# A change to a kernel

A Trainium2 kernel in raw Bass. Each change is traced through the code before it is run; then its result is given, and at the end why.

## The inputs

From the reference program:

~~~python
kernel_name = 'mk_gnn_resnorm_d2_gnn_r8_96c75d'
~~~

The reference program's inputs, by name, type and shape:

~~~text
x: float32 [12500, 64]
src: int32 [412500]
dst: int32 [412500]
edge_attr_2: float32 [412500, 2]
edge_attr_64: float32 [412500, 64]
L1_gnn_flux_Wh: float32 [3, 64, 64]
L1_gnn_flux_bh: float32 [3, 64]
L1_gnn_flux_Wo: float32 [64, 128]
L1_gnn_flux_bo: float32 [128]
L1_gnn_flux_ln_w: float32 [128]
L1_gnn_flux_ln_b: float32 [128]
L1_gnn_a_Wh: float32 [3, 64, 64]
L1_gnn_a_bh: float32 [3, 64]
L1_gnn_a_Wo: float32 [64, 64]
L1_gnn_a_bo: float32 [64]
L1_gnn_a_ln_w: float32 [64]
L1_gnn_a_ln_b: float32 [64]
~~~

## The kernel

This version passes the check below. Parts that the changes do not touch are left out, as marked.

~~~python
from contextlib import ExitStack, contextmanager
import concourse.bass as bass
import concourse.mybir as mybir
F32 = mybir.dt.float32
BF16 = mybir.dt.bfloat16
I32 = mybir.dt.int32
U8 = mybir.dt.uint8
FP8 = mybir.dt.float8e4
ALU = mybir.AluOpType
ACT = mybir.ActivationFunctionType
AX = mybir.AxisListType.X
P = 128
N = 12500
E = 412500
# ... lines 15 to 35 left out
QUAD = 4
# ... lines 37 to 50 left out
HE = 1024
TL = HE // P
HS = -(-E // HE)
SUB = HE // 2
SUBS = 2 * HS
# ... lines 56 to 60 left out
RB = 8
W5, SC = 5 * C + 2, 2 * C + 2
# ... lines 63 to 67 left out
PARTS = GC // GB
# ... lines 69 to 77 left out
DONE = (HS - RB - (HS - RB) % RB - DONE_LAG * RB) // RB
DONE_PEEL = RB + (HS - RB) % RB + DONE_LAG * RB
HG = JG // 2
BLK2 = BLK + SLOTS + 8
J0 = 2 * DONE
JL = J - J0
assert 0 < DONE < PAIRS - 1 and JL > 1 and HS - RB > DONE_PEEL
CLEARS = 101
LONE_AT = (HS - 1) % RB
LONE_FIRST = LONE_AT + RB
LONES = (HS - LONE_FIRST + RB - 1) // RB
LONE_QUEUES = 8
PEEL = DONE_PEEL + 2 * RB
ACT_FROM, ACT_TURNS, ACT_AHEAD = DONE_PEEL + RB, 14, 19
# ... lines 92 to 98 stand in the diff
Z = T * C // CLEARS
class Chunk:
    def __init__(self, r, place, ring=NB, twice=0):
        self.r, self.place, self.ring, self.twice = r, place, ring, twice
        self.c = r * ring + place
        self.b, self.b2 = place % ring, place % 2
        self.turn = r + place // ring
        self.turn2 = r * (ring // 2) + place // 2
        self.turn4 = r * (ring // 4) + place // 4
        self.fifth = r * (ring // 5) + place // 5
    def before(self):
        return Chunk(self.r, self.place - 1, self.ring)
    def back(self, k):
        return Chunk(self.r, self.place - k, self.ring, self.twice)
def chunks(eng, body, total=CH, ring=NB, more=0):
    peel = ring + (total - ring) % ring + more * ring
    for c in range(peel):
        body(Chunk(0, c, ring))
    with eng.Fori(0, (total - peel) // ring) as r:
        for j in range(ring):
            body(Chunk(r, peel + j, ring))
def double_turns(eng, body, total, peel):
    assert (total - peel) % (2 * RB) == 0
    for c in range(peel):
        body(Chunk(0, c, RB))
    with eng.Fori(0, (total - peel) // (2 * RB)) as r:
        for j in range(2 * RB):
            body(Chunk(2 * r, peel + j, RB, r))
def early(h, n):
    return isinstance(h.c, int) and h.c < n
# ... lines 129 to 137 left out
class Chain:
    def __init__(self, eng, sem):
        self.eng, self.sem, self.base, self.n = eng, sem, 0, 0
    def link(self, ins):
        self.n += 1
        ins.then_inc(self.sem, 1)
        self.eng.wait_ge(self.sem, self.base + self.n)
    def at(self, base):
        self.base, self.n = base, 0
def build_program(nc, x, src, dst, nvec, fWh, fbh, fWo, fbo, flw, flb, aWh, abh, aWo, abo, alw, alb, out):
    scratch = lambda name, shape, dt=F32: nc.dram_tensor(name, shape, dt).ap()
# ... lines 149 to 154 left out
    T4 = scratch("table", (NP, ROW))
# ... lines 156 to 158 left out
    A = scratch("adjacency", (DP * P, WROW), U8)
    DST = scratch("dst_padded", (EP + BLK2,))
    SRC2 = scratch("src_split", (EP, 2), BF16)
    T5 = scratch("node_table", (NP, W5))
# ... lines 163 to 165 left out
    BASE = scratch("bases", (RR * ER // SUB,), I32)
    BASE_F = scratch("bases_f", (RR * ER // SUB,))
    ACC = scratch("node_sums", (NP, SC))
    LONE = scratch("lone_rows_at", (LONES + ACT_LONES, P), I32)
    top = ExitStack()
    with top:
        sb = lambda name, shape, dt=F32: top.enter_context(nc.sbuf_tensor(name, shape, dt))
        ident = sb("ident", [P, P])
        eps_col = sb("eps_col", [P, 1])
        end_idx = sb("end_idx", [P, J], I32)
        start_idx = sb("start_idx", [P, J], I32)
# ... lines 177 to 179 left out
        beyond = sb("beyond", [P, 1], I32)
        ones = sb("ones", [P, P])
        held = ExitStack()
        src_at = held.enter_context(nc.sbuf_tensor("src_at", [P, 2 * HQ, GC], I32))
        near_at = held.enter_context(nc.sbuf_tensor("near_at", [P, HQ, 2 * GC], BF16))
        slot_at = held.enter_context(nc.sbuf_tensor("slot_at", [P, J], I32))
        picked = held.enter_context(nc.sbuf_tensor("picked", [P, PICKS, 2, SLOTS, 2], BF16))
        with ExitStack() as ctx:
# ... lines 188 to 192 left out
            wide_src, dst_f = work_buf[:, 0:NEAR + T].bitcast(I32), nv_buf[:, 0:T]
# ... lines 194 to 199 left out
        with nc.If(general == 0):
            nc.all_engine_barrier()
            with semaphores(nc) as ahead_sem, nc.sbuf_tensor("edge_et", [P, RB, 4, TL], F32) as et:
                et_in = [ahead_sem(f"edge_et_in{b}") for b in range(2)]
                with ExitStack() as ctx:
                    x_parts = [ctx.enter_context(nc.sbuf_tensor(f"x_parts{i}", [P, J, 3 * C], BF16)) for i in range(2)]
                    values = ctx.enter_context(nc.sbuf_tensor("values", [P, 2 * J, DUO], BF16))
                    win = ctx.enter_context(nc.sbuf_tensor("win", [P, 2, 2, J, P], U8))
# ... lines 208 to 211 left out
                edge_pass(nc, src, LONE, T5, X1, Y3, ET, et, et_in, NEAR16, BASE, BASE_F, ACC, ident, eps_col, aWh, abh, aWo, abo, cnt, alw, alb, out)
            nc.all_engine_barrier()
        held.close()
        with nc.Else():
            nc.all_engine_barrier()
            with ExitStack() as ctx:
                sb = lambda name, shape, dt=F32: ctx.enter_context(nc.sbuf_tensor(name, shape, dt))
                src_sb = sb("src_sb", [P, T], I32)
                keep = sb("keep", [P, T])
                first_dst = sb("first_dst", [P, 1], I32)
                lead_idx = sb("lead_idx", [P, 1], I32)
# ... lines 223 to 228 left out
                for layer, table in ((1, x), (2, X), (3, X)):
                    gcn_pass(nc, f"l{layer}", table, src_sb, keep, S, run_end)
# ... lines 231 to 242 left out
def prepare(nc, src, dst, DST, wide_src, dst_f, src_in, dst_written, ident, eps_col, ones, node_ramp, rises, row_key):
    with semaphores(nc) as sem_, ExitStack() as ctx:
        sem = lambda name: sem_(f"prep_{name}")
        sb = lambda name, shape, dt=F32: ctx.enter_context(nc.sbuf_tensor(f"prep_{name}", shape, dt))
        dst_i = sb("dst_i", [P, T], I32)
# ... lines 248 to 255 left out
        def bring_in(eng, own, e, signal, padded, count):
            rows = e[0:(P - 1) * T].rearrange("(p t) -> p t", p=P - 1)
            eng.dma_start(own[0:96, :], rows[0:96, :]).then_inc(signal, 16)
            eng.wait_ge(padded, count)
            eng.dma_start(own[96:P - 1, :], rows[96:P - 1, :]).then_inc(signal, 16)
            eng.dma_start(own[P - 1:P, 0:E_LAST], e[(P - 1) * T:E].rearrange("(p t) -> p t", p=1)).then_inc(signal, 16)
# ... lines 262 to 318 left out
        sb = lambda name, shape, dt=F32: ctx.enter_context(nc.sbuf_tensor(f"all_{name}", shape, dt))
# ... lines 320 to 385 left out
def find_nodes(nc, x, src, dst, nvec, XP, DST, SRC2, ET, NEAR16, BASE, BASE_F, work_buf, nv_buf, wide_src, src_in, dst_written,
               src_f, node_ramp, rises, row_key, ident, ones, cnt, has, rcnt, end_idx, start_idx, beyond, src_at, near_at, slot_at, picked):
    with semaphores(nc) as sem_, ExitStack() as ctx:
        sem = lambda name: sem_(f"find_{name}")
        sb = lambda name, shape, dt=F32: ctx.enter_context(nc.sbuf_tensor(f"find_{name}", shape, dt))
# ... lines 391 to 409 left out
        base, base_i, after, gap = sb("base", [RR, 8]), sb("base_i", [RR, 8], I32), sb("after", [RR, 2], I32), sb("gap", [RR, 8])
# ... lines 411 to 437 left out
        lanes_ready, placed = sem("lanes_ready"), sem("placed")
# ... lines 439 to 480 left out
        def _(pe):
# ... lines 482 to 490 left out
            for k in range(NG):
# ... lines 492 to 496 left out
                mm.then_inc(placed, 1)
# ... lines 498 to 517 left out
        def _(act):
            def load(k):
# ... lines 520 to 523 left out
                for to, e in ((e_dst[:, b, :], dst), (e_src[:, b, :], src)):
                    rows = e[0:(RR - 1) * ER].rearrange("(r t) -> r t", t=ER)
                    act.dma_start(to[0:96, :], rows[0:96, cols]).then_inc(e_in[b], 16)
                    act.dma_start(to[96:RR - 1, :], rows[96:RR - 1, cols]).then_inc(e_in[b], 16)
# ... lines 528 to 542 left out
            for k in range(4):
# ... lines 544 to 546 left out
                for g in range(8):
# ... lines 548 to 550 left out
                    to = work[:, b, :, f * TL + 4 * u:f * TL + 4 * u + 4]
                    if f == 0:
                        to = to.bitcast(I32)
                    act.activation(to, edge_ps[turn % 2][:, :, :].rearrange("p t r -> p r t"), ACT.Copy).then_inc(e_taken, 1)
# ... lines 555 to 568 left out
        def _(sp):
# ... lines 570 to 593 left out
            for t in range(2 * HQ):
                at_edge = sp.value_load(first_at[0:1, t:t + 1], min_val=0, max_val=E - SPAN)
                for to, e in ((src_at, src), (span_dst.rearrange("p (t c) -> p t c", c=GC), dst)):
                    sp.dma_start(to[:, t, :], e[bass.ds(at_edge, SPAN)].rearrange("(p c) -> p c", c=GC)).then_inc(spans_in, 16)
        @block.vector
        def _(dve):
# ... lines 600 to 692 left out
            for g in range(NG):
# ... lines 694 to 700 left out
                dve.wait_ge(placed, g + 1)
# ... lines 702 to 754 left out
def gather_rows(pool, XP, src_at, rows, used, fetched, before, ahead=None):
    ring = len(fetched)
    for b in range(BLKS):
# ... lines 758 to 760 left out
        if before + b >= ring:
            pool.wait_ge(used, before + b - ring + 1)
        for e in range(2 * GB):
            i, at = (m * 2 * GB + e) // GC, (m * 2 * GB + e) % GC
            pool.indirect_dma_start(rows[:, b % ring, e, :], None, XP.rearrange("p (j c) -> (p j) c", c=3 * C),
                                    bass.IndirectOffsetOnAxis(ap=src_at[:, 2 * k + i, at:at + 1], axis=0))\
                .then_inc(fetched[b % ring], 16)
def first_layer(nc, SRC2, A, XP, XP2, parts, rcnt, cnt, ident, src_at, near_at, slot_at, picked, values, win):
    now, new = parts
    with semaphores(nc) as sem_, ExitStack() as ctx:
        sem = lambda name: sem_(f"one_{name}")
        sb = lambda name, shape, dt=F32: ctx.enter_context(nc.sbuf_tensor(f"one_{name}", shape, dt))
# ... lines 773 to 780 left out
        rows = sb("rows", [P, 2, 2 * GB, 3 * C], BF16)
        sel = sb("sel", [P, 2, GB, P, 2], BF16)
        count = [ctx.enter_context(nc.psum_tensor(f"one_count{s}", [P, 2, 512], F32)) for s in range(2)]
# ... lines 784 to 788 left out
        listed, hot_ready, counted, taken, issued, storing = (
            sem(n) for n in ("listed", "hot_ready", "counted", "taken", "issued", "storing"))
# ... lines 791 to 813 left out
        def _(sp):
            def store(h):
                sp.wait_ge(taken, (h.c + 1) * QUADS)
                sp.sem_inc(storing, 1)
                sp.dma_start(A[bass.ds(h.c * P, P), :],
                             win[:, h.b, :, :, :].rearrange("p h j n -> p (h j n)")).then_inc(stored[h.b], 16)
            def table(h):
                sp.wait_ge(made, h.c + 1)
                sp.sem_inc(storing, 1)
                sp.dma_start(XP2[:, bass.ds((h.c + HQ) * 6 * C, 6 * C)],
                             new[:, bass.ds((h.c + HQ) * 2, 2), :].rearrange("p j c -> p (j c)")).then_inc(tabled, 16)
            def step(h):
                if not early(h, 2):
                    store(h.back(2))
                if not early(h, 3):
                    table(h.back(3))
# ... lines 830 to 840 left out
        def _(dve):
# ... lines 842 to 866 left out
            def trim(h):
                om.at(h.c)
                own = picked[:, h.place % PICKS, :, :, 0]
                if not early(h, PICKED):
                    dve.wait_ge(slots_in[h.place % PICKS], 32 * (h.fifth + (h.place % PICKS >= PICKED)))
# ... lines 872 to 874 left out
            def step(h, more=True):
                dve.wait_ge(slots_ready, h.c + 1)
                for k in range(BLOCKS):
                    if k == 1 and more:
                        trim(h.back(-1))
                    if not early(h, 1) or k >= HOTS:
                        dve.wait_ge(counted, h.c * QUADS + (k - HOTS + 1) * (NBK // QUAD))
                    ns = slice(k * NBK, (k + 1) * NBK)
                    ids = lambda i, n: slot[:, h.b2, i, ns].rearrange("p (g n) -> p g n", n=DUO).unsqueeze(2)\
                        .broadcast_to([P, NBK // DUO, n, DUO])
                    ramp = lambda lo, n: values[:, lo:lo + n, :].unsqueeze(1).broadcast_to([P, NBK // DUO, n, DUO])
                    dve.tensor_tensor(low[:, k % HOTS, :, :, :], ramp(1, P), ids(0, P), ALU.is_equal)
                    dve.tensor_tensor(high[:, k % HOTS, :, :, :], ramp(0, 2 * J), ids(1, 2 * J), ALU.is_equal)\
                        .then_inc(hot_ready, 1)
                    if k == 4 and not early(h, 2):
                        finish(h.back(2))
                    if k == 2 and not early(h, 1):
                        pick(dve, h.back(1), sel, values, near_at, used, sel_ready, 0)
                    if k == 6 and h.place % PARTS == 0 and not early(h, 1):
                        edge_finish(h)
# ... lines 895 to 900 left out
        def _(pe):
# ... lines 902 to 914 left out
            def step(h, more=True):
                for s in range(QUADS):
# ... lines 917 to 922 left out
                    for i in range(QUAD):
                        k, g = s // (NBK // QUAD) % HOTS, s % (NBK // QUAD)
                        to = count[s % 2][:, i // 2, (i % 2) * 2 * J:(i % 2 + 1) * 2 * J]
# ... lines 926 to 952 left out
        def _(act):
# ... lines 954 to 963 left out
            def step(h, more=True):
                if not early(h, 2):
                    act.wait_ge(stored[h.b], 16 * h.turn)
                    act.wait_ge(summed, h.c - 1)
                for s in range(QUADS):
                    act.wait_ge(counted, h.c * QUADS + s + 1)
                    act.sem_inc(issued, 1)
                    to = win[:, h.b, :, :, s * QUAD:(s + 1) * QUAD].bitcast(FP8).rearrange("p h j (b n) -> p (h j) b n", b=2)
                    act.activation(to, count[s % 2][:, :, 0:4 * J].rearrange("p b (n v) -> p v b n", n=2),
                                   ACT.Copy, saturate=True).then_inc(taken, 1)
                    if s == 5 and more:
                        list_slots(h.back(-1))
# ... lines 976 to 985 left out
def edge_sums(pe, b, sel, rows, edge_acc, sel_ready, fetched, edge_made, used, layer):
    m, ring = b.place % PARTS, len(fetched)
    pe.wait_ge(fetched[b.place % ring], 16 * 2 * GB * (layer * BLKS // ring + (b.turn2 if ring == 2 else b.fifth) + 1))
# ... lines 989 to 1002 left out
class Item:
    def __init__(self, h, edge):
        assert h.ring == 2 * PARTS
        place = h.place + h.place // PARTS - edge
        self.n = h.r * (2 * PARTS + 2) + place
        self.slot, self.b2 = place % RN, place % 2
        self.turn = h.r * ((2 * PARTS + 2) // RN) + place // RN
# ... lines 1010 to 1019 left out
def later_layers(nc, A, XP2, XP3, parts, rcnt, src_at, near_at, values, win, x, T5, X1, Y3, eps_col, ident,
                 fWh, fbh, fWo, fbo, flw, flb, aWh, alw, alb, ET, et, et_in):
    with semaphores(nc) as sem_, ExitStack() as ctx:
        sem = lambda name: sem_(f"two_{name}")
        sb = lambda name, shape, dt=F32: ctx.enter_context(nc.sbuf_tensor(f"two_{name}", shape, dt))
        xw, rest = sb("xw", [P, 2, C]), sb("rest", [P, 2, C])
        xp = sb("xp", [P, 2, 3, C], BF16)
        rows = sb("rows", [P, PARTS, 2 * GB, 3 * C], BF16)
# ... lines 1028 to 1045 left out
        flux_ps = [ctx.enter_context(nc.psum_tensor(f"two_flux{i}", [P, 2, 2 * P], F32))[:, 0, :].rearrange("p (j c) -> p j c", j=2)
# ... lines 1047 to 1050 left out
        issued, summed, order, made, storing = (sem(n) for n in ("issued", "summed", "order", "made", "storing"))
# ... lines 1052 to 1055 left out
        sems = {k: sem(k) for k in names.split()}
# ... lines 1057 to 1078 left out
            def step(h):
                act.wait_ge(made, h.c + 1)
                act.sem_inc(issued, 1)
                pair = pair_of(h, 0) + HQ
                act.dma_start(XP3[:, bass.ds(pair * 6 * C, 6 * C)],
                              parts[0][:, bass.ds(pair * 2, 2), :].rearrange("p j c -> p (j c)")).then_inc(tabled, 16)
                if early(h, 3) and not early(h, 2):
                    set_up()
# ... lines 1087 to 1117 left out
        def _(sp):
# ... lines 1119 to 1124 left out
            def bring_x(it):
                if from_item(it, RN):
                    sp.wait_ge(sems["normed"], it.n - RN + 1)
                    sp.sem_inc(storing, 1)
# ... lines 1129 to 1134 left out
            def store(it):
                sp.wait_ge(sems["y3_done"], it.n + 1)
                sp.sem_inc(storing, 1)
# ... lines 1138 to 1142 left out
                sp.sem_inc(storing, 1)
# ... lines 1144 to 1146 left out
            def step(h):
                load(h, 1)
                for it in items(h):
                    bring_x(it)
                if not early(h, 4):
                    for it in items(h.back(4)):
                        store(it)
# ... lines 1154 to 1162 left out
        def _(pe):
# ... lines 1164 to 1177 left out
            def last(it):
                if from_item(it, 2):
                    pe.wait_ge(sems["o_used"], it.n - 1)
                to = flux_ps[it.b2].rearrange("p j c -> p (j c)")
# ... lines 1182 to 1184 left out
                pe.matmul(to, hT[2][:, :], WO[:, :, :].rearrange("p h c -> p (h c)"), start=False, stop=True).then_inc(sems["o_ready"], 1)
            stages = (turn, first, lambda it: hidden(it, 1), lambda it: hidden(it, 2), last)
            def step(h, layer, ending=False):
                b, now = (h.b2 + layer) % 2, parts[1 - layer]
                if layer or not early(h, 2):
                    pe.wait_ge(brought[b], 16 * (layer * ((DP + 1 - b) // 2) + h.turn2))
                if not early(h, 2):
                    pe.wait_ge(made, layer * DP + h.c - 1)
                elif layer:
                    pe.wait_ge(made, layer * DP)
                    pe.wait_ge(edge_made, layer * HQ)
                pe.sem_inc(issued, 1)
                due = items(h.back(1)) if layer and not early(h, 1) else []
                begins = (120, 20)
                if ending and h.c == DP - 1:
                    due, begins = items(h.back(1)) + items(h)[:1], (92, 12)
                for at in range(2 * J):
                    half, j = at // J, at % J
                    if at == J and not early(h, 1) and not (ending and h.c == DP - 1):
                        edge_sums(pe, h.back(1), sel, rows, edge_acc, sel_ready, fetched, edge_made, used, layer)
                    for it, begin in zip(due[::-1], begins):
                        if at >= begin and (at - begin) % 18 == 0 and (at - begin) // 18 < len(stages):
                            stages[(at - begin) // 18](it)
                            pe.sem_inc(issued, 1)
                    mm = pe.matmul(acc[b][:, half * 3 * C:(half + 1) * 3 * C], win[:, b, half, j, :].bitcast(FP8),
                                   now[:, j, :], start=(j == 0), stop=(j == J - 1))
                mm.then_inc(summed, 1)
                if ending and h.c == DP - 2:
                    edge_sums(pe, h, sel, rows, edge_acc, sel_ready, fetched, edge_made, used, layer)
# ... lines 1214 to 1221 left out
        def _(dve):
# ... lines 1223 to 1239 left out
            def step(h):
                if not early(h, 1):
                    pick(dve, h.back(1), sel, ramp, near_at, used, sel_ready, 0)
                    if h.place % PARTS == 0:
                        k = h.fifth - 1
                        oe.at(k * 8)
                        dve.wait_ge(used, h.c)
                        mean(oe, edge_pairs, 2 * k, edge_made)
                o.at(h.c * 8)
                dve.wait_ge(summed, h.c + 1)
                mean(o, pairs_of(acc[h.b2]), 2 * pair_of(h, 0) + 2 * HQ, made)
# ... lines 1251 to 1309 left out
            def norm(it, sums, done, final=False):
# ... lines 1311 to 1318 left out
                dve.wait_ge(x_in[it.slot], 16 * (it.turn + (2 if isinstance(it.n, int) and it.n == PAIRS - 1 else 1)))
# ... lines 1320 to 1369 left out
def gcn_pass(nc, tag, table, src_sb, keep, S, run_end):
    with semaphores(nc) as sem_, ExitStack() as ctx:
        sem = lambda name: sem_(f"{tag}_{name}")
        sb = lambda name, shape, dt=F32: ctx.enter_context(nc.sbuf_tensor(f"{tag}_{name}", shape, dt))
        rows = sb("rows", [P, NB, K, C])
        idx = sb("idx", [P, NB, K], I32)
# ... lines 1376 to 1383 left out
        with nc.Block() as block:
# ... lines 1385 to 1390 left out
                def step(h):
                    if not (early(h, NB)):
                        sp.wait_ge(summed, h.c - (NB - 1))
                    sp.dma_start(idx[:, h.b, :], src_sb[:, bass.ds(h.c * K, K)]).then_inc(idx_ready[h.b], 16)
                    if not (early(h, 3)):
                        store(h.c - 3, (h.b + 1) % NB)
# ... lines 1397 to 1402 left out
            def _(pool):
                def step(h):
                    pool.wait_ge(idx_ready[h.b], 16 * (h.turn + 1))
                    if not (early(h, NB)):
                        pool.wait_ge(stored[h.b], 16 * h.turn)
                    pool.sem_inc(issued, 1)
                    for k in range(K):
                        pool.indirect_dma_start(rows[:, h.b, k, :], None, table,
                                                bass.IndirectOffsetOnAxis(ap=idx[:, h.b, k:k + 1], axis=0))\
                            .then_inc(gathered[h.b], 16)
# ... lines 1413 to 1417 left out
                def step(h):
                    o.at(h.c * (K + 1))
                    o.link(dve.tensor_copy(kc[:, h.b2, :], keep[:, bass.ds(h.c * K, K)]))
                    dve.wait_ge(gathered[h.b], 16 * K * (h.turn + 1))
                    if early(h, 1):
                        dve.wait_ge(carry_zero, 1)
                    else:
                        dve.wait_ge(summed, h.c)
                    for k in range(K):
                        prev = carry[:, :] if k == 0 else rows[:, h.b, k - 1, :]
                        o.link(dve.scalar_tensor_tensor(rows[:, h.b, k, :], prev, kc[:, h.b2, k:k + 1],
                                                        rows[:, h.b, k, :], ALU.mult, ALU.add))
                    dve.tensor_copy(carry[:, :], rows[:, h.b, K - 1, :]).then_inc(summed, 1)
# ... lines 1431 to 1436 left out
    sb = lambda name, shape, dt=F32: ctx.enter_context(nc.sbuf_tensor(f"{tag}_m_{name}", shape, dt))
# ... lines 1438 to 1465 left out
        pool.indirect_dma_start(S, bass.IndirectOffsetOnAxis(ap=lead_idx[:, 0:1], axis=0), carried[:, 0:width], None,
                                compute_op=ALU.add).then_inc(mended, 16)
# ... lines 1468 to 1472 left out
        sb = lambda name, shape, dt=F32: ctx.enter_context(nc.sbuf_tensor(f"{tag}_{name}", shape, dt))
# ... lines 1474 to 1515 left out
def end_turns():
    gained = 0
    for c in range(HS - RB, HS + 5):
        yield c, gained, False
        if c in (HS - RB, HS - RB + 2):
            gained += 1
            yield c, gained, True
def end_step(lag, least, c, gained, again):
    now = max(lag - gained, least)
    if c - now >= HS or again and now == max(lag - gained + 1, least):
        return None
# ... lines 1527 to 1532 stand in the diff
    ACT_BACK = 8
    with semaphores(nc) as sem_, ExitStack() as ctx:
        sem = lambda name: sem_(f"edge_{name}")
# ... lines 1536 to 1542 stand in the diff
        near = sb("near", [WK, RB, HE], BF16)
        yd = sb("yd", [WK, 4, 2, 3 * C], BF16)
        sel_t = sb("sel_t", [WK, 2, HE], BF16)
        sel = sb("sel", [P, RB, TL, NW])
        yc = sb("yc", [P, 2, TL, C])
        hT = [sb(f"h{i}", [P, 2, 4 * P]) for i in range(3)]
# ... lines 1549 to 1551 left out
        base_i = sb("base_i", [1, SUBS + 2], I32)
        base_f = sb("base_f", [P, SUBS + 2])
        gap = sb("gap", [P, SUBS])
        edge_of = sb("edge_of", [P, 2 * HS])
# ... lines 1556 to 1570 left out
        node_sums, own = sb("node_sums", [P, 2, SC]), sb("own", [P, 2, W5])
# ... lines 1572 to 1575 left out
        end_sums, end_own, end_x = sb("end_sums", [P, JL, SC]), sb("end_own", [P, JL, W5]), sb("end_x", [P, JL, C])
# ... lines 1577 to 1584 left out
        names = ("cleared loaded setup order_a order_b ramps issued y_made tp_made sel_made h0_made h1_made h2_made m1_made m2_made "
                 "zp_made zp_used sq_made ssq_made std_made order_v v_made n_kept n_made weighed scaled raw_made raw_out edge_set fold_made seg_out stored padded storing base_in "
                 "done_in done_used done_squares done_rooted done_made done_out order_c "
                 "end_rows_in end_sums_in end_squares end_rooted end_made end_out order_e")
        sems = {k: sem(k) for k in names.split()}
        ring = lambda name, n: [sem(f"{name}{b}") for b in range(n)]
        gathered = ring("gathered", RB)
        near_in, yd_in = ring("near_in", 2), ring("yd_in", 4)
        lone_src_in, lone_scaled, lone_listed, lone_at_in, lone_placed = (
# ... lines 1594 to 1601 stand in the diff
            return eng.value_load(base_i[0:1, bass.ds(s, 1)], min_val=0, max_val=N - 1)
        def several(engine, a, most, why):
            return nc.values_load_multi_w_load_instructions(a, engines=(engine,), min_val=0, max_val=most, skip_runtime_bounds_check_because=why)[1]
        def fetch_rows(eng, engine, mine, at, to, signals):
# ... lines 1606 to 1612 stand in the diff
            eng.wait_ge(sems["seg_out"], h.c + 1)
            eng.sem_inc(sems["storing"], 1)
            if u == 0 and early(h, 1):
                eng.wait_ge(sems["padded"], 16)
            else:
                eng.wait_ge(sems["stored"], (2 * h.c + u) * 16)
            eng.sem_inc(sems["storing"], 1)
            eng.dma_start(ACC[bass.ds(at, NW), :], seg[u * NW:(u + 1) * NW, h.b, :]).then_inc(sems["stored"], 16)
        @block.sync
        def _(sp):
            L = sems["loaded"]
            sp.dma_start(base_i[:, :], BASE.rearrange("(o s) -> o s", o=1)[:, 0:SUBS + 2]).then_inc(sems["base_in"], 16)
            first = src[LONE_FIRST * HE:(LONE_FIRST + (LONES - 1) * RB) * HE].rearrange("(k t) -> k t", t=RB * HE)[:, 0:P]
# ... lines 1626 to 1630 left out
            sp.dma_start(lone_src[LONES - 1:LONES, :], src[(HS - 1) * HE:(HS - 1) * HE + P].rearrange("(k t) -> k t", k=1)).then_inc(lone_src_in, 16)
# ... lines 1632 to 1644 left out
            sp.dma_start(LONE[0:LONES, :], lone_bytes[:, :]).then_inc(lone_listed, 16)
            sp.dma_start(LONE[LONES:LONES + ACT_LONES, :], act_bytes[:, :]).then_inc(lone_listed, 16)
            sp.wait_ge(sems["base_in"], 16)
            bases = []
            def out_of_pair(pair):
                sp.wait_ge(sems["done_made"], pair + 1)
                sp.sem_inc(sems["storing"], 1)
# ... lines 1652 to 1683 stand in the diff
                        sp.wait_ge(sems["v_made"], h.c - 4)
                        sp.sem_inc(sems["storing"], 1)
                        sp.wait_ge(sems["n_made"], h.c - 4)
                        sp.sem_inc(sems["storing"], 1)
                    if not early(h, 4):
                        sp.dma_start(et[:, h.b:h.b + 4, :, :].rearrange("p s f t -> p s (f t)"),
# ... lines 1690 to 1692 left out
                    bases[:] = several(mybir.EngineType.SP, base_i[0:1, bass.ds(2 * h.c, RB)], N - 1, "bases are held at or under the last node")
                at_turn = 2 * (h.place % 4)
                if h.place == PEEL and at_turn:
                    bases[at_turn:] = several(mybir.EngineType.SP, base_i[0:1, bass.ds(2 * h.c, RB - at_turn)], N - 1, "bases are held at or under the last node")
# ... lines 1697 to 1699 left out
                if not early(h, DONE_PEEL):
                    turn, pair = (h.place - DONE_PEEL) % RB, h.r + (h.place - DONE_PEEL) // RB
                    if turn == 0:
                        sp.wait_ge(sems["stored"], (h.c - BACK) * 2 * 16)
                        sp.sem_inc(sems["storing"], 1)
                        sp.wait_ge(sems["done_used"], pair + 1)
                        sp.sem_inc(sems["storing"], 1)
                        sp.dma_start(node_sums[:, :, :], ACC.rearrange("(j p) c -> p j c", p=P)[:, bass.ds(2 * pair, 2), :]).then_inc(sems["done_in"], 16)
                        sp.dma_start(own[:, :, :], T5.rearrange("(j p) c -> p j c", p=P)[:, bass.ds(2 * pair, 2), :]).then_inc(sems["done_in"], 16)
# ... lines 1709 to 1722 stand in the diff
            for c in range(HS - RB - ACT_BACK, HS):
                for u in range(2):
                    store(sp, Chunk(0, c, RB), u)
                if c == HS - 7:
                    out_of_pair(DONE - 1)
            sp.wait_ge(sems["stored"], 2 * HS * 16)
            sp.sem_inc(sems["storing"], 1)
            sp.dma_start(end_sums[:, :, :], tiles(ACC)).then_inc(sems["end_sums_in"], 16)
            sp.wait_ge(sems["end_made"], 1)
            sp.sem_inc(sems["storing"], 1)
# ... lines 1733 to 1735 left out
            sp.sem_inc(sems["storing"], 1)
            sp.wait_ge(sems["end_out"], 32)
        @block.gpsimd
        def _(pool):
# ... lines 1740 to 1743 left out
            def step(h):
                pool.wait_ge(et_in[h.b // 4], 16 * (h.turn + 1))
                if not early(h, RB):
                    pool.wait_ge(sems["raw_made"], h.c - RB + 1)
                pool.sem_inc(sems["issued"], 1)
# ... lines 1749 to 1755 stand in the diff
                        pool.sem_inc(sems["issued"], 1)
                    pool.indirect_dma_start(rows[:, h.b, t, :], None, T5,
                                            bass.IndirectOffsetOnAxis(ap=et[:, h.b, 0, t:t + 1].bitcast(I32), axis=0))\
                        .then_inc(gathered[h.b], 32 if (lone or apart) and t == TL - 1 else 16)
            double_turns(pool, step, HS, PEEL)
        @block.tensor
        def _(pe):
            pe.wait_ge(sems["setup"], 1)
            def turn(h):
# ... lines 1765 to 1769 left out
                for pr in range(4):
                    to = tp[:, pr * P:(pr + 1) * P]
                    pe.matmul(to, yc[:, h.b % 2, 2 * pr:2 * pr + 2, :].rearrange("p t c -> p (t c)"), ident[:, :], is_transpose=True, start=True, stop=False)
                    for e in range(2):
                        t = 2 * pr + e
                        mm = pe.matmul(to, yd[:, h.b % 4, pr // 2, (1 - e) * C:(3 - e) * C], sel_t[:, h.b % 2, t * P:(t + 1) * P],
# ... lines 1776 to 1783 left out
            def last(h):
# ... lines 1785 to 1787 left out
                to = zp[h.b % 2]
                pe.matmul(to[:, :, :].rearrange("p t c -> p (t c)"), ones[:, :], bo3[:, :, :].rearrange("p t c -> p (t c)"),
                          start=True, stop=False)
                for pr in range(4):
                    mm = pe.matmul(to[:, 2 * pr:2 * pr + 2, :].rearrange("p t c -> p (t c)"), hT[2][:, h.b % 2, pr * P:(pr + 1) * P],
# ... lines 1793 to 1816 left out
            def step(h):
                turn(h)
                for k, run in stages:
                    if not early(h, k):
                        run(h.back(k))
            stages = ((1, lambda h: layer(h, 1)), (2, lambda h: layer(h, 2)), (3, last), (5, sums), (6, join))
            chunks(pe, step, HS - RB, RB)
            for c, gained, again in end_turns():
                if c < HS and not again:
# ... lines 1826 to 1831 left out
        def _(act):
# ... lines 1833 to 1868 left out
            def list_rows(h):
                if h.place == ACT_FROM:
                    act.wait_ge(lone_listed, 32)
                    act.dma_start(act_at[:, :], LONE[bass.ds(LONES + h.twice, 1), :]).then_inc(act_at_in, 16)
            def fetch_own(h):
                turn = h.place - ACT_FROM - 1
                if turn < 0 or turn >= ACT_TURNS:
                    return
                if turn == 0:
                    act.wait_ge(act_at_in, 16 * (h.twice + 1))
                    act.sem_inc(sems["issued"], 1)
                    act.wait_ge(act_placed, 16 * (h.twice + 1))
                    act.sem_inc(sems["issued"], 1)
                fetch_rows(act, mybir.EngineType.Activation, range(ACT_FETCHED[turn], ACT_FETCHED[turn + 1]), act_at, act_rows, act_in)
            def step(h):
                ats = None
                if not early(h, ACT_BACK):
                    ats = several(mybir.EngineType.Activation, base_i[0:1, bass.ds(2 * h.back(ACT_BACK).c, 2)], N - 1, "bases are held at or under the last node")
                    store(act, h.back(ACT_BACK), 0, ats[0])
                take_y(h)
                for k, run in stages[:3]:
                    if not early(h, k):
                        run(h.back(k))
                if not early(h, ACT_BACK):
                    store(act, h.back(ACT_BACK), 1, ats[1])
                for k, run in stages[3:]:
                    if not early(h, k):
                        run(h.back(k))
                done_root(h)
                list_rows(h)
                fetch_own(h)
            def done_root(h):
                if not early(h, DONE_PEEL) and (h.place - DONE_PEEL) % RB == 4:
                    act.wait_ge(sems["done_squares"], h.r + (h.place - DONE_PEEL) // RB + 1)
# ... lines 1903 to 1905 left out
            double_turns(act, step, HS - RB, ACT_FROM)
            for c, gained, again in end_turns():
                if c < HS and not again:
# ... lines 1909 to 1918 left out
        def _(dve):
# ... lines 1920 to 1923 left out
            dve.sem_inc(act_placed, 16)
            dve.wait_ge(lone_src_in, 64)
            dve.tensor_scalar(act_bytes[:, :], act_src[:, :], float(4 * W5), None, ALU.mult).then_inc(lone_scaled, 1)
            dve.tensor_scalar(lone_bytes[:, :], lone_src[:, :], float(4 * W5), None, ALU.mult).then_inc(lone_scaled, 1)
# ... lines 1928 to 1976 left out
            def flux(h, behind=LAG):
# ... lines 1978 to 1980 left out
                to = rows[:, h.b, :, X_F0:X_F0 + C]
# ... lines 1982 to 1986 left out
                dve.tensor_tensor(to, to, n0, ALU.mult).then_inc(sems["order_v"], 1)
# ... lines 1988 to 1990 left out
                dve.tensor_tensor(to, to, part[:, :, :], ALU.add).then_inc(sems["v_made"], 1)
# ... lines 1992 to 2003 left out
            def scale(h):
# ... lines 2005 to 2014 left out
                to = rows[:, h.b, :, X_F0:X_F0 + C]
                dve.tensor_tensor(to, to, part[:, :, :], ALU.subtract).then_inc(sems["scaled"], 1)
# ... lines 2017 to 2052 left out
            def step(h):
                spread(h)
                if not early(h, 1):
                    flux(h.back(1))
                if not early(h, LAG):
                    squared(h.back(LAG))
                if not early(h, DONE_PEEL):
                    done(h, (h.place - DONE_PEEL) % RB)
                if not early(h, LAG):
                    scale(h.back(LAG))
# ... lines 2063 to 2104 left out
        sb = lambda name, shape, dt=F32: ctx.enter_context(nc.sbuf_tensor(f"mlp_{name}", shape, dt))
# ... lines 2106 to 2130 left out
        sems = {k: sem(k) for k in names.split()}
# ... lines 2132 to 2284 left out
def flux_pass(nc, T4, B, NV, S4, src_sb, keep, first_dst, run_end, ident, eps_col, aWh, abh, aWo, abo):
    Q = K // 2
    H = K * C // 512
    with semaphores(nc) as sem_, ExitStack() as ctx:
        sem = lambda name: sem_(f"flux_{name}")
        sb = lambda name, shape, dt=F32: ctx.enter_context(nc.sbuf_tensor(f"flux_{name}", shape, dt))
        ps = lambda name, shape: ctx.enter_context(nc.psum_tensor(f"flux_{name}", shape, F32))
        rows = sb("rows", [P, NB, K, ROW])
# ... lines 2293 to 2321 left out
        sems = {k: sem(k) for k in names.split()}
        ring = lambda name, n: [sem(f"{name}{b}") for b in range(n)]
# ... lines 2324 to 2346 left out
            def step(h):
                if not early(h, NB):
                    sp.wait_ge(sems["summed"], h.c - (NB - 1))
                sp.dma_start(idx[:, h.b, :], src_sb[:, bass.ds(h.c * K, K)]).then_inc(idx_ready[h.b], 16)
                sp.dma_start(nv[:, h.b, :, :].rearrange("p k c -> p (k c)"),
                             NVv[:, bass.ds(h.c * (2 * K), 2 * K)]).then_inc(nv_ready[h.b], 16)
                if not early(h, 2):
                    sp.wait_ge(sems["y_turned"], h.c - 1)
                sp.dma_start(yr[:, h.b2, :, :].rearrange("p k c -> p (k c)"),
                             Bv[:, bass.ds(h.c * (K * C), K * C)]).then_inc(yr_ready[h.b2], 16)
                if not early(h, 3):
                    store(h.c - 3, (h.b2 + 1) % 2)
# ... lines 2359 to 2367 left out
            def step(h):
                pool.wait_ge(idx_ready[h.b], 16 * (h.turn + 1))
                if not early(h, NB):
                    pool.wait_ge(sems["v_done"], h.c - (NB - 1))
                pool.sem_inc(sems["issued"], 1)
                for k in range(K):
                    pool.indirect_dma_start(rows[:, h.b, k, :], None, T4,
                                            bass.IndirectOffsetOnAxis(ap=idx[:, h.b, k:k + 1], axis=0))\
                        .then_inc(gathered[h.b], 16)
# ... lines 2377 to 2380 left out
            def step(h):
                pe.wait_ge(sems["h0_ready"], h.c + 1)
                if not early(h, 1):
                    pe.wait_ge(sems["h_ready"], h.c * 6 - 4)
                for q in range(Q):
                    mm = pe.transpose(tp[:, q * P:(q + 1) * P], h0[:, h.b2, 2 * q:2 * q + 2, :].rearrange("p k c -> p (k c)"),
                                      ident[:, :])
                    if q % 4 == 3:
                        mm.then_inc(sems["turned"], 1)
                for i, m in ((0, mp), (1, mp2)):
                    for half in range(H):
                        pe.wait_ge(sems["h_ready"], h.c * 6 + i * H + half + 1)
                        cols = slice(512 * half, 512 * half + 512)
                        pe.matmul(m[:, cols], W[:, i, :], hT[i][:, cols], start=True, stop=True).then_inc(sems["m_ready"], 1)
                if not early(h, 1):
                    pe.wait_ge(sems["z_used"], h.c)
                for half in range(H):
                    pe.wait_ge(sems["h_ready"], h.c * 6 + 2 * H + half + 1)
                    pe.matmul(zp[:, 512 * half:512 * half + 512], ones[0:1, :], bo8[0:1, :, :].rearrange("p j c -> p (j c)"),
                              start=True, stop=False)
                    for q in range(4):
                        cols = slice((4 * half + q) * P, (4 * half + q + 1) * P)
                        mm = pe.matmul(zp[:, cols], hT[2][:, cols], WO[:, :], start=False, stop=(q == 3))
                    mm.then_inc(sems["z_ready"], 1)
# ... lines 2405 to 2454 left out
            def step(h):
                turn_y(h)
                if not early(h, 1):
                    layers(h.before())
# ... lines 2459 to 2538 left out
            def step(h):
                spread(h)
                if not early(h, 1):
                    combine(h.before())
# ... lines 2543 to 2551 left out
        sb = lambda name, shape, dt=F32: ctx.enter_context(nc.sbuf_tensor(f"fin_{name}", shape, dt))
# ... lines 2553 to 2646 left out
~~~

## The check

Each version is built for the chip and then run in the instruction-level simulator with its race detector on. The run must end, and the outputs must be finite and agree with the reference within bounds. A version can fail by a data race, a semaphore race, a deadlock, NaN or inf, wrong values, a read of memory that it has not written, or a refusal by the build. The simulator fills memory that was never written with NaN and refuses most reads of bytes that still belong to an earlier tile.

## Change 1, to the kernel above

~~~diff
--- before.py
+++ after.py
@@ -92,7 +92,8 @@
 ACT_TARGET = ACT_FROM + ACT_AHEAD
 ACT_LONES = (HS - RB - ACT_FROM) // (2 * RB)
 ACT_FETCHED = tuple(8 * k + 4 * max(0, k - 10) for k in range(ACT_TURNS + 1))
-LONE_FETCHED = (0, 20, 40, 60, 80, 96, 112, P)
+ROW_PARTS = 2
+LONE_TURN = P // RB
 assert ACT_FETCHED[-1] == P and PEEL <= ACT_TARGET < PEEL + 2 * RB and ACT_TARGET + 2 * RB * (ACT_LONES - 1) < HS
 assert ACT_TARGET % RB != LONE_AT and (HS - RB - ACT_FROM) % (2 * RB) == 0 and (HS - PEEL) % (2 * RB) == 0
 assert E - (HS - 1) * HE >= P and LONE_FIRST + (LONES - 1) * RB == HS - 1
@@ -1527,6 +1528,9 @@
     return ring_step(c - now)
 def ring_step(c):
     return Chunk((c - DONE_PEEL) // RB, DONE_PEEL + (c - DONE_PEEL) % RB, RB)
+def sp_end(c):
+    turns = (HS - 2 * RB - PEEL) // (2 * RB)
+    return Chunk(2 * turns, c - 2 * RB * turns, RB, turns)
 def edge_pass(nc, src, LONE, T5, X1, Y3, ET, et, et_in, NEAR16, BASE, BASE_F, ACC, ident, eps_col, aWh, abh, aWo, abo, cnt, alw, alb, out):
     LAG = 4
     BACK = STORE_LAG
@@ -1536,7 +1540,7 @@
         sb = lambda name, shape, dt=F32: ctx.enter_context(nc.sbuf_tensor(f"edge_{name}", shape, dt))
         ps = lambda name, shape: ctx.enter_context(nc.psum_tensor(f"edge_{name}", shape, F32))
         rows = sb("rows", [P, RB, TL, W5])
-        lone_rows, lone_at = sb("lone_rows", [P, W5]), sb("lone_at", [1, P], I32)
+        lone_rows, lone_at = sb("lone_rows", [P, 2, W5]), sb("lone_at", [1, 2, P], I32)
         act_rows, act_at = sb("act_rows", [P, W5]), sb("act_at", [1, P], I32)
         lone_src, lone_bytes = sb("lone_src", [LONES, P], I32), sb("lone_bytes", [LONES, P], I32)
         act_src, act_bytes = sb("act_src", [ACT_LONES, P], I32), sb("act_bytes", [ACT_LONES, P], I32)
@@ -1594,8 +1598,9 @@
             sem(n) for n in ("lone_src_in", "lone_scaled", "lone_listed", "lone_at_in", "lone_placed"))
         lone_in, act_in = ring("lone_in", LONE_QUEUES), ring("act_in", LONE_QUEUES)
         act_at_in, act_placed = sem("act_at_in"), sem("act_placed")
-        lone_number = lambda h: h.r + (h.place - LONE_AT - 1) // RB
-        row_bytes = lambda a: a.bitcast(U8).rearrange("o (a c) -> o a c", a=2)
+        lone_number = lambda h: h.r + (h.place - LONE_AT) // RB
+        lone_side = lambda h: (h.place - LONE_AT) // RB % 2
+        row_bytes = lambda a: a.bitcast(U8).rearrange("o (a c) -> o a c", a=ROW_PARTS)
         n_loaded = 16 * (2 * (2 + 3 + 1) + 4)
         block = ctx.enter_context(nc.Block())
         def base_of(eng, s):
@@ -1606,7 +1611,7 @@
             begins = several(engine, at[0:1, mine.start:mine.stop], (N - 1) * 4 * W5, "node numbers of the edges' sources")
             table = T5.rearrange("n c -> (n c)").bitcast(U8)
             for i, begin in zip(mine, begins):
-                eng.dma_start(row_bytes(to[i:i + 1, :]), table[bass.ds(begin, 4 * W5)].rearrange("(o a c) -> o a c", o=1, a=2))\
+                eng.dma_start(row_bytes(to[i:i + 1, :]), table[bass.ds(begin, 4 * W5)].rearrange("(o a c) -> o a c", o=1, a=ROW_PARTS))\
                     .then_inc(signals[i % LONE_QUEUES], 16)
         def store(eng, h, u, at=None):
             at = base_of(eng, 2 * h.c + u) if at is None else at
@@ -1652,32 +1657,32 @@
                 sp.dma_start(out[bass.ds(2 * P * pair, 2 * P), :].rearrange("(j p) c -> p j c", p=P), res[:, :, :]).then_inc(sems["done_out"], 16)
             def list_lone(h):
                 n = lone_number(h)
-                if early(h, LONE_AT + 2):
+                if early(h, LONE_AT + 1):
                     sp.wait_ge(lone_listed, 32)
                     sp.sem_inc(sems["storing"], 1)
-                sp.dma_start(lone_at[:, :], LONE[bass.ds(n, 1), :]).then_inc(lone_at_in, 16)
+                sp.dma_start(lone_at[:, lone_side(h), :], LONE[bass.ds(n, 1), :]).then_inc(lone_at_in, 16)
             def fetch_lone(h, turn):
-                n = lone_number(h)
                 if turn == 0:
-                    sp.wait_ge(lone_at_in, 16 * (n + 1))
+                    sp.wait_ge(lone_at_in, 16 * (lone_number(h) + 1))
                     sp.sem_inc(sems["storing"], 1)
-                    if not early(h, LONE_AT + 2):
-                        sp.wait_ge(lone_placed, 16 * n)
-                        sp.sem_inc(sems["storing"], 1)
-                fetch_rows(sp, mybir.EngineType.SP, range(LONE_FETCHED[turn], LONE_FETCHED[turn + 1]), lone_at, lone_rows, lone_in)
+                if turn == 0 and not early(h, LONE_AT + 2 * RB):
+                    sp.wait_ge(lone_placed, 16 * (lone_number(h) - 1))
+                    sp.sem_inc(sems["storing"], 1)
+                side = lone_side(h)
+                fetch_rows(sp, mybir.EngineType.SP, range(LONE_TURN * turn, LONE_TURN * (turn + 1)), lone_at[:, side, :], lone_rows[:, side, :], lone_in)
             def place_rows(h, n, arrived, fetched_rows, placed):
                 for q in range(LONE_QUEUES):
                     sp.wait_ge(arrived[q], 16 * P // LONE_QUEUES * (n + 1))
                     sp.sem_inc(sems["storing"], 1)
                 sp.wait_ge(sems["raw_made"], h.c - RB + 1)
                 sp.sem_inc(sems["storing"], 1)
-                sp.dma_start(rows[:, h.b, 0, :], fetched_rows[:, :]).then_inc(placed, 16)
+                sp.dma_start(rows[:, h.b, 0, :], fetched_rows).then_inc(placed, 16)
             def step(h):
-                turn_of_lone = (h.place - LONE_AT - 1) % RB
+                turn_of_lone = (h.place - LONE_AT) % RB
                 if not early(h, 4):
                     sp.wait_ge(sems["tp_made"], h.c - 3)
                     sp.sem_inc(sems["storing"], 1)
-                if turn_of_lone == 0 and not early(h, LONE_AT + 1):
+                if turn_of_lone == 0 and not early(h, LONE_AT) and not (isinstance(h.c, int) and h.c == HS - 1):
                     list_lone(h)
                 if h.place % 4 == 0:
                     if not early(h, RB):
@@ -1709,14 +1714,15 @@
                         sp.dma_start(x_own[:, :, :], X1.rearrange("(j p) c -> p j c", p=P)[:, bass.ds(2 * pair, 2), :]).then_inc(sems["done_in"], 16)
                     elif turn == 1 and not early(h, DONE_PEEL + RB):
                         out_of_pair(pair - 1)
-                if not early(h, LONE_AT + 1):
-                    if turn_of_lone < RB - 1:
-                        fetch_lone(h, turn_of_lone)
-                    else:
-                        place_rows(h, lone_number(h), lone_in, lone_rows, lone_placed)
+                if not early(h, LONE_AT) and not (isinstance(h.c, int) and h.c == HS - 1):
+                    fetch_lone(h, turn_of_lone)
+                if turn_of_lone == 0 and not early(h, LONE_FIRST):
+                    place_rows(h, lone_number(h) - 1, lone_in, lone_rows[:, 1 - lone_side(h), :], lone_placed)
                 if h.place == ACT_TARGET:
-                    place_rows(h, h.twice, act_in, act_rows, act_placed)
-            double_turns(sp, step, HS, PEEL)
+                    place_rows(h, h.twice, act_in, act_rows[:, :], act_placed)
+            double_turns(sp, step, HS - 2 * RB, PEEL)
+            for c in range(HS - 2 * RB, HS):
+                step(sp_end(c))
             tiles = lambda a: a.rearrange("(j p) c -> p j c", p=P)[:, J0:J, :]
             sp.dma_start(end_own[:, :, :], tiles(T5)).then_inc(sems["end_rows_in"], 16)
             sp.dma_start(end_x[:, :, :], tiles(X1)).then_inc(sems["end_rows_in"], 16)
@@ -1749,7 +1755,7 @@
                 lone, apart = h.place % RB == LONE_AT and not early(h, LONE_FIRST), h.place == ACT_TARGET
                 for t in range(1 if lone or apart else 0, TL):
                     if lone and t == TL - 1:
-                        pool.wait_ge(lone_placed, 16 * (lone_number(h) + 1))
+                        pool.wait_ge(lone_placed, 16 * lone_number(h))
                         pool.sem_inc(sems["issued"], 1)
                     if apart and t == TL - 1:
                         pool.wait_ge(act_placed, 16 * (h.twice + 2))
~~~

### Trace

1. The hunks in order.
 - Constants: `LONE_FETCHED` goes. `ROW_PARTS = 2` and `LONE_TURN = P // RB` = 16 come in.
 - `sp_end(c)`: a new helper that makes a Chunk for the last 16 chunks.
 - `lone_rows` becomes [P, 2, W5] and `lone_at` [1, 2, P].
 - `lone_number` shifts by one place, `lone_side` is new, and `row_bytes` uses `ROW_PARTS`.
 - `fetch_rows` uses `ROW_PARTS`.
 - `list_lone`, `fetch_lone`, `place_rows`, `step`: two sides, semaphores `lone_at_in`, `lone_in[0..7]`, `lone_placed`.
 - The tail of `step`: order of `fetch_lone` and `place_rows`; the SP loop ends at HS - 16 with 16 unrolled steps after it.
 - Pool: the wait on `lone_placed` is renumbered.

2. Constants. HE = 1024, so HS = ceil(412500/1024) = 403. RB = 8, LONE_AT = 402 % 8 = 2, LONE_FIRST = 10, LONES = 400 // 8 = 50. With L = DONE_LAG (its line is left out), DONE_PEEL = 11 + 8L, PEEL = 27 + 8L, ACT_FROM = 19 + 8L. The assert (403 - PEEL) % 16 == 0 makes 376 - 8L a multiple of 16, so L is odd.

3. Does the split SP loop cover every chunk? `double_turns(sp, step, HS - 2 * RB, PEEL)` needs (387 - 27 - 8L) % 16 == 0; 360 - 8L with L odd satisfies it (L = 1: 352 = 22 * 16). `turns` is the same quotient. `sp_end(387)` gives place 387 - 16*turns = PEEL, r = 2*turns, c = 387; c = 402 gives place PEEL + 15. This equals the old last trip with integers. `h.twice` = turns at ACT_TARGET, as in the old loop. At place PEEL, `at_turn` = 2 * (PEEL % 4) = 6, and `bases[6:]` is reloaded, so no register from the loop is carried over. Coverage closes.

4. Numbering. `lone_number` is now r + (place - 2) // 8, that is (c - 2) // 8, since r = 2*trip adds 8 chunks per unit. At c = 2..9 it is 0, at 10..17 it is 1, at 394..401 it is 49, at 402 it is 50. LONE row n belongs to chunk 10 + 8n. Row 0 is fetched at c = 2..9 and placed at c = 10; row 49 is fetched at 394..401 and placed at 402. Pool at c = 10 waits `16 * lone_number(h)` = 16, one placement; at 402 it waits 800, fifty placements. At 402 list and fetch are skipped by `h.c == HS - 1`, so LONE row 50 (the ACT part) is never used for SP. The numbering closes.

5. Sides. h.r is even inside the loop, so `(place - 2) // 8 % 2` equals n % 2. At c = 10 the new side is 1, and the placement reads `1 - lone_side(h)` = 0, where row 0 was fetched. At 402 the side is 0 and placement reads 1, where n = 49 went. Correct.

6. Overwrite of `lone_rows`. At c = 18, n = 2, `early(h, 18)` is false, so SP waits `lone_placed` >= 16, the placement of n = 0, before writing side 0. At c = 10 side 1 is fresh. At most one placement is in flight at that wait: row 1's is issued only later in the same step. This reuse is ordered.

7. `lone_at`. The list DMA at c = 2 comes after the `lone_listed` wait of 32; fetch turn 0 waits `lone_at_in` >= 16(n + 1), with one increment per listing and each listing waited for before the next. Each turn reads 16 entries, 8 turns, 128 in all. Side n % 2 is rewritten two listings later, after SP itself has loaded its values in earlier steps. No fault there.

8. Operands. `lone_at[:, side, :]` is [1, P] and `lone_rows[:, side, :]` is [P, W5]; `to[i:i+1, :]` is one row of 4*W5 bytes split in two, as before. `several` loads 16 values at once against 20 at most before. Growth is one row of W5 floats plus 512 bytes per partition; no total can be formed.

9. `lone_in`, the counting semaphore. Each fetched row does `.then_inc(signals[i % LONE_QUEUES], 16)`. One lone chunk puts 128 / 8 = 16 rows on each queue, 256 increments. `place_rows` waits `arrived[q]` >= `16 * P // LONE_QUEUES * (n + 1)` = 256 for n = 0. Question: can increments other than row set 0's reach that value?

10. In the old step the seven fetch turns ended and turn 7 did `place_rows`, so the next set was issued only after the wait. The new step runs `fetch_lone(h, turn_of_lone)` first and `place_rows` second at turn 0. At c = 10: `fetch_lone(h, 0)` for n = 1 issues rows 0..15, two per queue, so each `lone_in[q]` has 32 further increments in flight. Only then does SP wait for 256. The pending total is 288 against a threshold of 256.

11. Does anything order set 0 before set 1's first rows? Between the last turn of set 0 (c = 9) and the fetch at c = 10, the lone waits printed are `lone_at_in` >= 32, which counts only the list DMAs; the `lone_placed` wait is skipped because c < 18. Other printed waits are on `tp_made`, `v_made`, `n_made` and the like, none tied to the completion of the row fetches. The Trainium skill's DMA page says completion is not FIFO per issuing engine, and that two DMAs in flight sharing one semaphore let a wait pass before the earlier one has fully landed. So two of set 1's rows can stand in for two of set 0's on a queue.

12. Consequence: the wait is met by different increments, and the placement DMA may read `lone_rows[:, 0, :]` while a row of set 0 is still landing. The pattern repeats at c = 18, 26, ..., 394 (thresholds 512, 768, ...). Only at 402, where no fetch is issued, is the count exact. The two sides separate the bytes but not the eight semaphores.

13. Other places. `act_in` keeps its guard: ACT waits `act_placed` before its next set, so its wait in `place_rows` remains exact. The `raw_made` wait for `rows[:, h.b, 0, :]` is unchanged, and the placement still happens at the same chunk as before, so no new cycle of waits appears.

14. Weighing. Numbering, sides, the loop tail and buffer reuse hold. The ambiguous wait on `lone_in` at c = 10 is structural, present whatever the timing, and precedes the possible data race on `lone_rows` that follows from it. The forecast is a semaphore race.

Verdict before the run: it fails with a semaphore race (chance of passing: 10 in 100).

### Result

The version failed with a semaphore race.

~~~text
SemaphoreRace: SP (I-36564) waits for semaphore $170 edge_lone_in0 >= 256, which can be met by SP (I-35984) (incremented it to 16), SP (I-35992) (incremented it to 32), SP (I-36047) (incremented it to 48), SP (I-36055) (incremented it to 64), SP (I-36131) (incremented it to 80), SP (I-36139) (incremented it to 96), SP (I-36196) (incremented it to 112), SP (I-36204) (incremented it to 128), SP (I-36261) (incremented it to 144), SP (I-36269) (incremented it to 160), SP (I-36326) (incremented it to 176), SP (I-36334) (incremented it to 192), SP (I-36414) (incremented it to 208), SP (I-36422) (incremented it to 224), SP (I-36479) (incremented it to 240), SP (I-36487) (incremented it to 256) and also by SP (I-36047) (incremented it to 48), SP (I-36055) (incremented it to 64), SP (I-36131) (incremented it to 80), SP (I-36139) (incremented it to 96), SP (I-36196) (incremented it to 112), SP (I-
~~~

## Trying a fix

Steps 9 to 12 found this fault: the wait of 256 is on edge_lone_in0, and its second list, cut short, leaves out I-35984 and I-35992. Each side needs its own eight semaphores and count; that keeps the next fetch ahead of the placement, as the change intends.

~~~diff
--- before.py
+++ after.py
@@ -1597,5 +1597,5 @@
         lone_src_in, lone_scaled, lone_listed, lone_at_in, lone_placed = (
             sem(n) for n in ("lone_src_in", "lone_scaled", "lone_listed", "lone_at_in", "lone_placed"))
-        lone_in, act_in = ring("lone_in", LONE_QUEUES), ring("act_in", LONE_QUEUES)
+        lone_in, act_in = [ring(f"lone_in_{s}_", LONE_QUEUES) for s in range(2)], ring("act_in", LONE_QUEUES)
         act_at_in, act_placed = sem("act_at_in"), sem("act_placed")
         lone_number = lambda h: h.r + (h.place - LONE_AT) // RB
@@ -1670,5 +1670,5 @@
                     sp.sem_inc(sems["storing"], 1)
                 side = lone_side(h)
-                fetch_rows(sp, mybir.EngineType.SP, range(LONE_TURN * turn, LONE_TURN * (turn + 1)), lone_at[:, side, :], lone_rows[:, side, :], lone_in)
+                fetch_rows(sp, mybir.EngineType.SP, range(LONE_TURN * turn, LONE_TURN * (turn + 1)), lone_at[:, side, :], lone_rows[:, side, :], lone_in[side])
             def place_rows(h, n, arrived, fetched_rows, placed):
                 for q in range(LONE_QUEUES):
@@ -1718,5 +1718,6 @@
                     fetch_lone(h, turn_of_lone)
                 if turn_of_lone == 0 and not early(h, LONE_FIRST):
-                    place_rows(h, lone_number(h) - 1, lone_in, lone_rows[:, 1 - lone_side(h), :], lone_placed)
+                    turn_of_side = h.twice + ((h.place - LONE_AT) // RB - 1) // 2
+                    place_rows(h, turn_of_side, lone_in[1 - lone_side(h)], lone_rows[:, 1 - lone_side(h), :], lone_placed)
                 if h.place == ACT_TARGET:
                     place_rows(h, h.twice, act_in, act_rows[:, :], act_placed)
~~~

Set n then counts only with sets of its own side, to 256 * (n // 2 + 1). Set 2 reaches side 0 at chunk 18, after the wait of chunk 10 and the wait on `lone_placed`, so no later increment can stand in. `h.twice` plus the place gives n // 2 in the peel, the loop and `sp_end`. Eight more semaphores are needed; $170 for the first of the old ring suggests room. A left-out use of `lone_in` or a second hidden race remains possible, but a pass is likely. Chance of passing: 85 in 100.

The patched version passed the check.

The pass confirms that the separate counts remove the race and that eight more semaphores fit; the patched version was not run on a chip. The patch cures the fault: each wait counts one side's rows, and `fetch_lone` still precedes `place_rows`. It gives up only those semaphores, none of the change. `act_in` needs no mending, since step 13's `act_placed` wait guards it. The three hunks were tested only together.

## Why change 1 failed

The rule comes from the check's semaphore model: an increment that a wait did not count is safe when it is ordered after that wait, or after the increments that the wait counted; it races when it is ordered after neither and can stand in for one that the wait counted. The rows of set 1 that SP issues at chunk 10 come before the wait of 256, and nothing orders their increments after those of set 0. Before the change, `place_rows` at turn 7 waited before turn 0 of the next set issued a row, so one ring of semaphores was enough.

Whether a chip is harmed was not run. The Trainium skill's DMA page says two in-flight DMAs sharing a semaphore can let a wait pass early.

The trace in hindsight. Steps 9 to 12 decided it, and their arithmetic holds: 16 rows and 256 per semaphore, 32 more issued before the wait, 288 against 256. Step 2 worked around the left-out `DONE_LAG` and needed only its parity. Step 8 left the space total unformed; the patched version shows that it fits. The failing run settles the semaphore doubt. The data race on `lone_rows` that step 12 named as a consequence was not reported; the patched version does not have it, since its per-side count is exact.

To carry over. When work that increments a semaphore is moved ahead of a wait on that semaphore, ask whether its increments are ordered after the increments that the wait counts. If they are not, and the pending total exceeds the threshold, they can stand in for counted ones, even where the buffers are separate. Separate semaphores per side are one cure, and it keeps the early fetch here.
